# A change to a kernel

A Trainium2 kernel in raw Bass. Each change is traced through the code before it is run; then its result is given, and at the end why.

## The inputs

From the reference program:

~~~python
kernel_name = 'mk_conv_preact_d2_conv_nhwc768_r2_3e757d'
~~~

The reference program's inputs, by name, type and shape:

~~~text
x: float32 [4, 32, 32, 384]
L0_conv_in_proj_w: float32 [384, 384]
L0_conv_conv_w: float32 [192, 1, 3, 3]
L0_conv_conv_b: float32 [192]
L0_conv_x_proj_w: float32 [4, 56, 192]
L0_conv_dt_projs_w: float32 [4, 192, 24]
L0_conv_dt_projs_b: float32 [4, 192]
L0_conv_A_logs: float32 [768, 16]
L0_conv_Ds: float32 [768]
L0_conv_out_norm_g: float32 [192]
L0_conv_out_norm_b: float32 [192]
L0_conv_out_proj_w: float32 [384, 192]
L1_conv_router_w: float32 [4, 384]
L1_conv_router_b: float32 [4]
L1_conv_fc1_w: float32 [4, 96, 384]
L1_conv_fc1_b: float32 [4, 96]
L1_conv_fc2_w: float32 [4, 384, 96]
L1_conv_fc2_b: float32 [4, 384]
~~~

## The kernel

This version passes the check below. Parts that the changes do not touch are left out, as marked.

~~~python
from contextlib import ExitStack
import concourse.bass as bass
from concourse import mybir
F32 = mybir.dt.float32
BF16 = mybir.dt.bfloat16
ALU = mybir.AluOpType
ACT = mybir.ActivationFunctionType
AX_X = mybir.AxisListType.X
P = 128
BATCH = 4
HW = 32
L = HW * HW
C = 384
NC = C // P
GN_GROUPS = 32
DI = 192
HALF = DI - P
N = 16
R = 24
DIRS = 4
KIND = 3
PAIRS = BATCH // 2
TT = L // P
PAD = HW + 2
EXPERTS = 4
HID = 96
BANK = 512
PIECES = 3
PR = 32
KEPT = ("wout", "gam", "bet", "wr", "rb", "w1", "b1", "w2", "b2", "spread", "eyeb", "wdt", "apar", "dpar", "mask", "ones")
PROJ = 4
UNITS = 4 * BATCH
CG = 3
NP = N // 2
STEPS = NP * CG
BLK = 8
RING = 4
CROWS = 3
TRIPLES = 3
LAG = 7
ROUNDS = 3
AHEAD = 2
LN2 = 0.693147
LOG_MAX = 80.0
Y_STORED = 16 * 3 * 4
def need(eng, semaphore, value):
    if isinstance(value, int) and value <= 0:
        return
    eng.wait_ge(semaphore, value)
def neighbours(chunk):
    assert C // GN_GROUPS <= P
    return [c for c in range(NC) if abs(c - chunk) <= 1]
def halves():
    return [slice(q * BANK, (q + 1) * BANK) for q in range(L // BANK)]
def unit_of(u):
    return u // 4, u // 2 % 2, u % 2
def chunks_of(u):
    order = [("Z", ch) for ch in range(4)] + [("BT", 0)]
    if u % 2 == 0:
        order += [("UT", ch) for ch in range(4)]
    return order + [("DUP", i) for i in range(2 * CG)]
CHUNK = {}
# ... lines 63 to 65 left out
def chunk_slot(what, i):
    return {"Z": 0, "BT": 4, "UT": 5, "DUP": 17}[what] + i
def u_load(b, what):
    return 3 * b + ("flat", "turned", "skip").index(what)
def load_rows(sp, d, keep, shared, u):
    b, o, s = unit_of(u)
    rows = keep["rows"]
    sp.dma_start(rows[0:R], d["xd"][b, o, 2 * PR + s * PR:2 * PR + s * PR + R]).then_inc(shared["rows_in"], 16)
    sp.dma_start(rows[PR:PR + N], d["xd"][b, o, s * PR:s * PR + N]).then_inc(shared["rows_in"], 16)
def load_u(sp, d, keep, shared, b, o):
    part = slice(b % 2 * HALF, (b % 2 + 1) * HALF)
    sp.dma_start(keep["u01"][:], d["u"][b // 2, o, b % 2]).then_inc(shared["u_in"], 16)
    for lh, q in enumerate(halves()):
        sp.dma_start(keep["u2"][lh * HALF:(lh + 1) * HALF], d["u"][b // 2, o, 2, part, q]).then_inc(shared["u_in"], 16)
def head(nc, d, keep, keep_from, shared):
    with ExitStack() as ctx:
        def sb(name, shape, dt=F32):
            return ctx.enter_context(nc.sbuf_tensor("h_" + name, shape, dt))
        def sem(name):
            return ctx.enter_context(nc.semaphore("h_" + name))
        eye, gavg = keep["eye"], keep["gavg"]
# ... lines 87 to 92 left out
        xn = sb("xn", [P, 2, NC, L])
# ... lines 94 to 107 left out
        big = [ctx.enter_context(nc.psum_tensor(f"h_big{i}", [P, L], F32)) for i in range(2)]
        pz = [ctx.enter_context(nc.psum_tensor(f"h_pz{i}", [P, BANK], F32)) for i in range(2)]
        pst = ctx.enter_context(nc.psum_tensor("h_pst", [P, BANK], F32))
        weights_in = {name: sem(f"{name}_in") for name in ("eye", "gavg", "win", "conv_p", "wx")}
# ... lines 112 to 121 left out
        xn_ready = sem("xn_ready")
# ... lines 123 to 134 left out
        U_STORED = 16 * 2 * KIND
        block = ctx.enter_context(nc.Block())
        def xd(pair, k):
            return pair * PROJ + k
        def use_t(b, c):
            return b * NC + c if b < 3 else b * NC + c + KIND
        def use_x(pair, kind):
            return 3 * NC + kind if pair == 0 else BATCH * NC + KIND + kind
        def use_p(pair, k):
            return BATCH * NC + PAIRS * KIND + xd(pair, k)
# ... lines 145 to 155 left out
            def store_z(pair):
                sp.wait_ge(z_ready, TT * (pair + 1))
                sp.dma_start(d["sz"][pair], zt[:]).then_inc(z_out, 16)
            def weights(**tiles):
                for name, t in tiles.items():
                    sp.dma_start(t[:], d[name]).then_inc(weights_in[name], 16)
# ... lines 162 to 200 left out
        def _(pe):
            pe.wait_ge(weights_in["eye"], 16)
            def big_for(use):
                if use >= 2:
                    pe.wait_ge(*emptied[use - 2])
                return big[use % 2]
            def transposes(b):
                pe.wait_ge(x_in[b], 16)
                for c in range(NC):
                    buf = big_for(use_t(b, c))
                    for t in range(TT):
                        mm = pe.transpose(buf[:, t * P:(t + 1) * P], xin[b % 2][:, t, c * P:(c + 1) * P], eye[:])
                    mm.then_inc(turned, 1)
            def averages(b, step):
# ... lines 215 to 222 left out
                else:
                    pe.wait_ge(var_stats, b + 1 if b < 2 else BATCH)
                for co in range(NC):
                    near = neighbours(co)
# ... lines 227 to 232 left out
            def in_proj_x(pair):
                pe.wait_ge(xn_ready, 2 * (pair + 1))
                pe.wait_ge(weights_in["win"], 16)
                for kind in range(KIND):
# ... lines 237 to 247 left out
            def in_proj_z(pair, tiles):
                for t in tiles:
                    i = pair * TT + t
                    need(pe, z_ready, i - 1)
                    for b in range(2):
                        for c in range(NC):
                            mm = pe.matmul(pz[i % 2][:, b * DI:(b + 1) * DI], xn[:, b, c, t * P:(t + 1) * P], win[:, c, DI:C],
                                           start=(c == 0), stop=(c == NC - 1))
                    mm.then_inc(z_done, 1)
            def x_proj(pair, tiles):
                for k in tiles:
                    o, b = k // 2, k % 2
                    src = xct if o else xc
                    pe.wait_ge(xct_ready if o else xc_ready, KIND * (pair + 1))
                    pe.wait_ge(weights_in["wx"], 16)
                    buf = big_for(use_p(pair, k))
                    rest_rows = slice(b * HALF, (b + 1) * HALF)
                    for q in halves():
                        pe.matmul(buf[:, q], wx[:, 2 * o], src[:, b, q], start=True, stop=False)
                        mm = pe.matmul(buf[:, q], wx[rest_rows, 2 * o + 1], src[rest_rows, 2, q], start=False, stop=True)
                    mm.then_inc(xd_done, 1)
# ... lines 269 to 291 left out
        def _(act):
            def copy_xt(b):
                for c in range(NC):
                    act.wait_ge(turned, b * NC + c + 1)
                    if b >= 2:
                        act.wait_ge(xt_out[b - 2], 16)
                        act.wait_ge(xn_ready, b - 1)
                    nc.scalar.copy(xt[:, b % 2, c], big[use_t(b, c) % 2][:]).then_inc(xt_ready, 1)
            def root(b):
                act.wait_ge(var_sums, b + 1 if b < 2 else BATCH)
                nc.scalar.activation(std[:, b], pst[:, (b * 2 + 1) * NC:(b * 2 + 2) * NC], ACT.Sqrt,
                                     bias=eps[:]).then_inc(std_ready, 1)
            def fill_xpad(pair, kinds):
                act.wait_ge(borders, 1)
                for kind in kinds:
                    act.wait_ge(xh_done, pair * KIND + kind + 1)
                    need(act, convolved[kind], pair * 9)
                    nc.scalar.copy(xpad[:, kind, 1:HW + 1, 1:HW + 1],
                                   big[use_x(pair, kind) % 2][:].rearrange("p (h w) -> p h w", h=HW)).then_inc(xpad_ready, 1)
            def silu_z(pair, tiles):
                for t in tiles:
                    i = pair * TT + t
                    act.wait_ge(z_done, i + 1)
                    need(act, z_out, 16 * pair)
                    nc.scalar.activation(zt[:, t], pz[i % 2][:, 0:2 * DI], ACT.Silu).then_inc(z_ready, 1)
            def silu_conv(pair, kind):
                act.wait_ge(weights_in["conv_p"], 16)
                act.wait_ge(convolved[kind], (pair + 1) * 9)
                need(act, u_out, U_STORED * pair)
                need(act, xct_ready, KIND * pair)
                need(act, xd_done, PROJ * pair)
                nc.scalar.activation(xc[:, kind], acc[:, kind], ACT.Silu, bias=conv_p[:, kind, 9:10]).then_inc(xc_ready, 1)
            def take_xd(pair, k):
                i = xd(pair, k)
                act.wait_ge(xd_done, i + 1)
                need(act, xd_out[i % 2], 16 * (i // 2))
                nc.scalar.copy(dbl[:, i % 2], big[use_p(pair, k) % 2][:]).then_inc(xd_taken, 1)
            copy_xt(0)
            copy_xt(1)
# ... lines 331 to 371 left out
        def _(dve):
            chain = ctx.enter_context(nc.semaphore("h_chain"))
            links = [0]
            def link(ins):
                links[0] += 1
                ins.then_inc(chain, 1)
                dve.wait_ge(chain, links[0])
            link(nc.vector.memset(eps[:], 1e-5))
            def channel_stats(b):
                for c in range(NC):
                    dve.wait_ge(xt_ready, b * NC + c + 1)
                    for h, q in enumerate(halves()):
                        last = nc.vector.bn_stats(st[:, c, h], xt[:, b % 2, c, q])
                    link(last)
                    last = nc.vector.bn_aggr(mv[:, b, c], st[:, c].rearrange("p a s -> p (a s)"))
                last.then_inc(chan_stats, 1)
            def about_group(b):
                dve.wait_ge(chan_stats, b + 1)
                dve.wait_ge(mean_sums, b + 1)
                link(nc.vector.tensor_copy(gmean[:, b], pst[:, b * 2 * NC:(b * 2 + 1) * NC]))
                link(nc.vector.tensor_tensor(dev[:, b], mv[:, b, :, 0], gmean[:, b], ALU.subtract))
                link(nc.vector.tensor_tensor(dev[:, b], dev[:, b], dev[:, b], ALU.mult))
                nc.vector.tensor_tensor(chan_var[:, b], mv[:, b, :, 1], dev[:, b], ALU.add).then_inc(var_stats, 1)
            def normalise(b):
                dve.wait_ge(std_ready, b + 1)
                link(nc.vector.reciprocal(rstd[:, b], std[:, b]))
                need(dve, z_done, TT * (b // 2))
                for c in range(NC):
                    last = nc.vector.tensor_scalar(xn[:, b % 2, c], xt[:, b % 2, c], gmean[:, b, c:c + 1],
                                                   rstd[:, b, c:c + 1], ALU.subtract, ALU.mult)
                last.then_inc(xn_ready, 1)
            channel_stats(0)
            about_group(0)
# ... lines 405 to 422 left out
        def _(pool):
            nc.gpsimd.memset(xpad[:], 0.0).then_inc(borders, 1)
            for pair in range(PAIRS):
                for kind in range(KIND):
                    pool.wait_ge(xc_ready, pair * KIND + kind + 1)
                    need(pool, u_out, U_STORED * pair)
                    need(pool, xd_done, PROJ * pair)
                    nc.gpsimd.tensor_copy(xct[:, kind].rearrange("p (w h) -> p h w", w=HW),
                                          xc[:, kind].rearrange("p (h w) -> p h w", h=HW)).then_inc(xct_ready, 1)
def scan(nc, d, keep, ys, shared):
    with ExitStack() as ctx:
        def sb(name, shape, dt=F32):
            return ctx.enter_context(nc.sbuf_tensor("s_" + name, shape, dt))
        def sem(name):
            return ctx.enter_context(nc.semaphore("s_" + name))
        eye, mask, rows, u01, u2, wdt = (keep[k] for k in ("eye", "mask", "rows", "u01", "u2", "wdt"))
# ... lines 439 to 454 left out
        pb = ctx.enter_context(nc.psum_tensor("s_pb", [P, 2, L], F32))
        py = ctx.enter_context(nc.psum_tensor("s_py", [P, L], F32))
        py2 = ctx.enter_context(nc.psum_tensor("s_py2", [P, BANK], F32))
        pm = ctx.enter_context(nc.psum_tensor("s_pm", [P, BANK], F32))
# ... lines 459 to 484 left out
        LAST = UNITS * STEPS
        U_LOADED, ROWS_LOADED = 16 * 3, 16 * 2
        def flow(s):
            return slice(None, None, -1) if s else slice(None)
        def tokens(t, blk):
            return t[:, blk::BLK]
        def build_d(eng, tt, u, piece, built):
            eng.wait_ge(chunk_taken, CHUNK[u, "BT", 0] + 1)
            need(eng, b_row, STEPS * (u - 1) + 6 * (piece + 1) if u else 0)
            rows_n = slice(4 * piece, 4 * piece + 4)
            shape = [P, 4 * BLK, HALF]
            tt(dd[:, rows_n].rearrange("p n k j -> p (n k) j"),
               bt[:, u % 2, rows_n].rearrange("p n k -> p (n k)").unsqueeze(2).broadcast_to(shape),
               mask[:].unsqueeze(1).broadcast_to(shape), ALU.mult).then_inc(built, 1)
        def round_cols(r):
            return slice(r * BANK, (r + 1) * BANK)
        def taken(b, o):
            return 2 * b + o
        @block.sync
        def _(sp):
            def load_crow(n):
                u = n // NP
                b, o, s = unit_of(u)
                need(sp, hc_ready, CG * (n - CROWS + 1))
                for par in range(2):
                    row = d["xd"][b, o, s * PR + N + 2 * (n % NP) + par]
                    sp.dma_start(crow[par * HALF:(par + 1) * HALF, n % CROWS], row.partition_broadcast(HALF))\
                      .then_inc(crow_in[n % CROWS], 16)
            def store_y(b, o):
                sp.wait_ge(y_taken, 2 * (taken(b, o) + 1))
                part = slice(b % 2 * HALF, (b % 2 + 1) * HALF)
                sp.dma_start(d["y"][b // 2, o, b % 2], y01[:]).then_inc(y_stored[b // 2], 16)
                for lh, q in enumerate(halves()):
                    sp.dma_start(d["y"][b // 2, o, 2, part, q], y2[lh * HALF:(lh + 1) * HALF]).then_inc(y_stored[b // 2], 16)
# ... lines 519 to 544 left out
        def _(pe):
# ... lines 546 to 574 left out
            def spread_b(u, i):
# ... lines 576 to 579 left out
                if i % 6 == 0:
                    piece = i // 6
                    pe.wait_ge(d_pool if piece % 2 else d_act, 2 * u + piece // 2 + 1)
                need(pe, h_ready, step - 1)
                for blk in range(BLK):
# ... lines 585 to 623 left out
        def _(act):
            def take_chunk(u, what, i):
# ... lines 626 to 638 left out
                if what == "DUP":
                    g, r = i // 2, i % 2
                    dst, src = dup[:, u % 2, g, r * BANK:(r + 1) * BANK], pm[:]
                nc.scalar.copy(dst, src).then_inc(chunk_taken, 1)
            def exponent(u, part):
                if part == 0:
                    act.wait_ge(chunk_taken, CHUNK[u, "Z", 3] + 1)
                    nc.scalar.activation(ez, zs, ACT.Abs).then_inc(abs_ready, 1)
                if part == 1:
                    act.wait_ge(abs_ready, u + 1)
                    nc.scalar.activation(ez, ez, ACT.Exp, scale=-1.0).then_inc(exp_ready, 1)
                if part == 2:
                    act.wait_ge(exp_ready, u + 1)
                    nc.scalar.activation(wz, ez, ACT.Identity, bias=1.0).then_inc(w_ready, 1)
            def logarithm(u, r):
                act.wait_ge(exp_ready, u + 1)
                act.wait_ge(chunk_taken, CHUNK[u, "DUP", 0])
                need(act, dt_ready, ROUNDS * u + r)
                nc.scalar.activation(pm[:], ez[:, round_cols(r)], ACT.Ln, bias=1.0).then_inc(ln_ready, 1)
            def build_rows(u, piece, lo, hi):
                if lo == 0:
                    act.wait_ge(chunk_taken, CHUNK[u, "BT", 0] + 1)
                    need(act, b_row, STEPS * (u - 1) + 6 * (piece + 1) if u else 0)
                for at in range(lo, min(hi, 4 * BLK)):
                    n, blk = 4 * piece + at // BLK, at % BLK
                    row = nc.scalar.activation(dd[:, n, blk], mask[:], ACT.Identity, scale=bt[:, u % 2, n, blk:blk + 1])
                if hi >= 4 * BLK:
                    row.then_inc(d_act, 1)
            def share(k):
                return 4 * BLK * k // 12
            def decay(step):
                u, i = step // STEPS, step % STEPS
                n, g = i // CG, i % CG
                b, o, s = unit_of(u)
                if n == 0:
                    act.wait_ge(chunk_taken, CHUNK[u, "DUP", 2 * g + 1] + 1)
                need(act, h_ready, step - RING + 1)
                col = ((o + 2 * s) * CG + g) * NP + n
                nc.scalar.activation(a[:, step % RING], dup[:, u % 2, g], ACT.Exp, scale=aneg[:, col:col + 1]).then_inc(a_ready, 1)
            def take_y(b):
                act.wait_ge(y_added, CG * NP * 4 * (b + 1))
                act.wait_ge(y_stored[b // 2], Y_STORED // 4 * (2 * (b % 2) + 1))
                nc.scalar.copy(y01[:], py[:]).then_inc(y_taken, 1)
                nc.scalar.copy(y2[:], py2[:]).then_inc(y_taken, 1)
            act.preload_act_table_set("natural_log_exp_and_others")
            act.wait_ge(amin_ready, 1)
# ... lines 685 to 724 left out
        def _(dve):
            def softplus(u, r, part):
                at = round_cols(r)
                count = ROUNDS * u + r + 1
                if part == 0:
                    dve.wait_ge(w_ready, u + 1)
                    dve.wait_ge(ln_ready, count)
                    nc.vector.scalar_tensor_tensor(pm[:], wz[:, at], -1.0, pm[:], ALU.add, ALU.subtract).then_inc(short_ready, 1)
                if part == 1:
                    dve.wait_ge(short_ready, count)
                    nc.vector.tensor_tensor(pm[:], ez[:, at], pm[:], ALU.subtract).then_inc(log_ready, 1)
                if part == 2:
                    dve.wait_ge(log_ready, count)
                    nc.vector.scalar_tensor_tensor(pm[:], ez[:, at], LN2, pm[:], ALU.mult, ALU.max).then_inc(floor_ready, 1)
                if part == 3:
                    dve.wait_ge(floor_ready, count)
                    nc.vector.scalar_tensor_tensor(zs[:, at], zs[:, at], 0.0, pm[:], ALU.max, ALU.add).then_inc(dt_ready, 1)
            def times_u(u):
                dve.wait_ge(dt_ready, ROUNDS * (u + 1))
                dve.wait_ge(chunk_taken, CHUNK[u - u % 2, "UT", 3] + 1)
                need(dve, b_row, STEPS * (u - 1))
                nc.vector.tensor_tensor(dtut[:, u % 2].rearrange("p k c -> p (k c)"), zs, ut[:].rearrange("p k c -> p (k c)"),
                                        ALU.mult).then_inc(dtu_ready, 1)
            def take_y(b):
                dve.wait_ge(y_added, CG * NP * (4 * b + 2))
                dve.wait_ge(u_in, U_LOADED * (u_load(b, "skip") + 1))
                if b:
                    dve.wait_ge(y_stored[(b - 1) // 2], Y_STORED // 4 * (2 * ((b - 1) % 2) + 2))
                nc.vector.scalar_tensor_tensor(y01[:], u01[:], dsum[:, 0:1], py[:], ALU.mult, ALU.add).then_inc(y_taken, 1)
                nc.vector.scalar_tensor_tensor(y2[:], u2[:], dsum[:, 1:2], py2[:], ALU.mult, ALU.add).then_inc(y_taken, 1)
            def step_h(step):
                s, n, g = step // STEPS % 2, step // CG, step % CG
                dve.wait_ge(b_row, step + 1)
                dve.wait_ge(a_ready, step + 1)
                need(dve, y_added, CG * (n - TRIPLES) + (2 if g < 2 else 3))
                f = flow(s)
                nc.vector.tensor_tensor_scan(h[:, step % (TRIPLES * CG), f], a[:, step % RING, f], pb[:, step % 2, f], 0.0,
                                             ALU.mult, ALU.add).then_inc(h_ready, 1)
# ... lines 763 to 784 left out
        def _(pool):
            def times_c(step):
                n = step // CG
                at = step % (TRIPLES * CG)
                if step % CG == 0:
                    pool.wait_ge(crow_in[n % CROWS], 32 * (n // CROWS + 1))
                pool.wait_ge(h_ready, step + 1)
                nc.gpsimd.tensor_tensor(h[:, at], h[:, at], crow[:, n % CROWS], ALU.mult).then_inc(hc_ready, 1)
            pool.wait_ge(shared["kept_in"], 16 * len(KEPT))
            build_d(pool, nc.gpsimd.tensor_tensor, 0, 1, d_pool)
# ... lines 795 to 801 left out
def add_orientations(eng, tt, ys, shared, pair):
    for kind in range(KIND):
        eng.wait_ge(shared["y0_in"], 16 * (pair + 1))
        eng.wait_ge(shared["y1_in"], 16 * (pair + 1))
        whole = ys["y0"][:, kind].rearrange("p (h w) -> p h w", h=HW)
        tt(whole, whole, ys["y1"][:, kind].rearrange("p (w h) -> p h w", w=HW), ALU.add).then_inc(shared["sum_ready"], 1)
def tail(nc, d, keep, ys, shared):
    with ExitStack() as ctx:
        def sb(name, shape, dt=F32):
            return ctx.enter_context(nc.sbuf_tensor("t_" + name, shape, dt))
        def sem(name):
            return ctx.enter_context(nc.semaphore("t_" + name))
        eye, gavg, wout, gam, bet, wr, rb, w1, b1, w2, b2, spread, eyeb = (
            keep[k] for k in ("eye", "gavg", "wout", "gam", "bet", "wr", "rb", "w1", "b1", "w2", "b2", "spread", "eyeb"))
        y0, y1 = ys["y0"], ys["y1"]
        yt = sb("yt", [P, TT, 2, DI])
# ... lines 818 to 833 left out
        x1 = sb("x1", [P, 2, NC, L])
        xn = sb("xn", [P, 2, NC, L])
        pr = sb("pr", [P, TT, EXPERTS])
        ex = sb("ex", [P, TT, EXPERTS])
        ge = sb("ge", [P, TT, EXPERTS])
        rank = sb("rank", [P, TT, EXPERTS])
        comb = sb("comb", [P, TT, EXPERTS])
        left = sb("left", [P, TT, EXPERTS])
        red = sb("red", [P, TT])
        parts = sb("parts", [P, TT, PIECES, PR], BF16)
        combt = sb("combt", [PIECES * PR, L], BF16)
        b2_hi = sb("b2_hi", [PIECES * PR, C], BF16)
        b2_mid = sb("b2_mid", [PIECES * PR, C], BF16)
        b2_rest = sb("b2_rest", [PIECES * PR, C])
        b2_parts = sb("b2_parts", [PIECES * PR, C], BF16)
        out = sb("out", [P, 4, C])
        big = [ctx.enter_context(nc.psum_tensor(f"t_big{i}", [P, L], F32)) for i in range(2)]
        small = [ctx.enter_context(nc.psum_tensor(f"t_small{i}", [P, BANK], F32)) for i in range(3)]
        stat = ctx.enter_context(nc.psum_tensor("t_stat", [P, BANK], F32))
        y0_in, y1_in, sum_ready = shared["y0_in"], shared["y1_in"], shared["sum_ready"]
        sz_in = sem("sz_in")
        xt_in = [sem(f"xt_in{b}") for b in range(BATCH)]
        yt_done = sem("yt_done")
        small_taken = sem("small_taken")
        ln_stat = sem("ln_stat")
        ln_std = sem("ln_std")
        yln = sem("yln")
        gate_ready = sem("gate_ready")
        back_done = sem("back_done")
        yg_ready = sem("yg_ready")
        op_done = sem("op_done")
        x1_ready = sem("x1_ready")
        stats = sem("stats")
        sums = sem("sums")
        std_ready = sem("std_ready")
        xn_ready = sem("xn_ready")
        lg_done = sem("lg_done")
        lg_ready = sem("lg_ready")
        ex_ready = sem("ex_ready")
        comb_ready = sem("comb_ready")
        ct_done = sem("ct_done")
        f1_done = sem("f1_done")
        gelu_ready = sem("gelu_ready")
        sp_done = sem("sp_done")
        hw_ready = sem("hw_ready")
        f2_done = sem("f2_done")
        b2_ready = sem("b2_ready")
        out_stored = [sem(f"out_stored{i}") for i in range(4)]
        block = ctx.enter_context(nc.Block())
        def stage(b):
            nxt = b + 1 < BATCH
            steps = [("F1", b, 1)]
            steps += [("STA", b + 1)] if nxt else []
            steps += [("CT", b)]
            steps += [("STB", b + 1)] if nxt else []
            steps += [("F1", b, 2), ("SP", b, 0), ("SP", b, 1), ("SP", b, 2)]
            steps += [("LG", b + 1), ("F1", b + 1, 0)] if nxt else []
            steps += [("F2", b, t) for t in range(TT)]
            steps += [("BK", 1, k) for k in range(KIND)] if b == 0 else []
            steps += [("OP", b + 2, c) for c in range(NC)] if b + 2 < BATCH else []
            return steps
        order = [("YT", 0, t) for t in range(TT)] + [("BK", 0, k) for k in range(KIND)]
        order += [("OP", 0, c) for c in range(NC)]
        order += [("OP", 1, 0), ("STA", 0), ("OP", 1, 1), ("STB", 0), ("OP", 1, 2)]
        order += [("YT", 1, t) for t in range(TT)]
        order += [("LG", 0), ("F1", 0, 0)]
        for b in range(BATCH):
            order += stage(b)
        large = [s for s in order if s[0] in ("BK", "OP", "F1", "SP")]
        little = [s for s in order if s[0] in ("YT", "CT", "F2")]
        def big_of(*step):
            return big[large.index(step) % 2]
        def small_of(*step):
            return small[little.index(step) % 3]
        def emptied(step):
            kind, b, i = step
            return {"BK": (yg_ready, b * KIND + i + 1), "OP": (x1_ready, b * NC + i + 1),
                    "F1": (gelu_ready, b * NC + i + 1), "SP": (hw_ready, b * NC + i + 1)}[kind]
        @block.sync
        def _(sp):
            sp.dma_start(sz[:].rearrange("p t b c -> p t (b c)"), d["sz"][0]).then_inc(sz_in, 16)
            sp.dma_start(xt[0], d["xt"][0].rearrange("c p l -> p c l")).then_inc(xt_in[0], 16)
            sp.wait_ge(shared["y_stored"][1], Y_STORED)
            sp.wait_ge(yt_done, TT)
            sp.dma_start(y0[:], d["y"][1, 0].rearrange("t p l -> p t l")).then_inc(y0_in, 16)
# ... lines 919 to 922 left out
            for b in range(BATCH):
                for t in range(TT):
                    i = b * TT + t
                    sp.wait_ge(small_taken, little.index(("F2", b, t)) + 1)
                    sp.dma_start(d["out"][b, t * P:(t + 1) * P, :], out[:, i % 4]).then_inc(out_stored[i % 4], 16)
                    if t == 0 and b + 2 < BATCH:
# ... lines 929 to 933 left out
        def _(pe):
            def y_to_tokens(pair, t):
                if t == 0:
                    pe.wait_ge(sum_ready, KIND * (pair + 1))
                for kind in range(KIND):
                    mm = pe.transpose(small_of("YT", pair, t)[:, kind * P:(kind + 1) * P], y0[:, kind, t * P:(t + 1) * P], eye[:])
                mm.then_inc(yt_done, 1)
            def gated_back(pair, kind):
                for t in range(TT):
                    if kind == 0:
                        pe.wait_ge(gate_ready, pair * TT + t + 1)
                    mm = pe.transpose(big_of("BK", pair, kind)[:, t * P:(t + 1) * P], gated[:, t, kind], eye[:])
                mm.then_inc(back_done, 1)
            def out_proj(b, c):
                pair, o = b // 2, b % 2
                r = slice(o * HALF, (o + 1) * HALF)
                pe.wait_ge(yg_ready, KIND * (pair + 1))
                for q in halves():
                    buf = big_of("OP", b, c)[:, q]
                    pe.matmul(buf, wout[:, 0, c * P:(c + 1) * P], yg[:, o, q], start=True, stop=False)
                    mm = pe.matmul(buf, wout[r, 1, c * P:(c + 1) * P], yg[r, 2, q], start=False, stop=True)
                mm.then_inc(op_done, 1)
            def average(b, step):
                pe.wait_ge(stats, 2 * b + step + 1)
                need(pe, lg_ready, b)
                for co in range(NC):
                    near = neighbours(co)
                    for ci in near:
                        rhs = mv[:, ci, 0:1] if step == 0 else chan_var[:, ci:ci + 1]
                        col = step * NC + co
                        mm = pe.matmul(stat[:, col:col + 1], gavg[:, ci * NC + co], rhs,
                                       start=(ci == near[0]), stop=(ci == near[-1]))
                mm.then_inc(sums, 1)
            def logits(b):
                pe.wait_ge(xn_ready, b + 1)
                for t in range(TT):
                    for c in range(NC):
                        mm = pe.matmul(stat[:, 64 + t * EXPERTS:64 + (t + 1) * EXPERTS], xn[:, b % 2, c, t * P:(t + 1) * P], wr[:, c],
                                       start=(c == 0), stop=(c == NC - 1))
                mm.then_inc(lg_done, 1)
            def first_layer(b, j):
                for q in halves():
                    for c in range(NC):
                        mm = pe.matmul(big_of("F1", b, j)[:, q], w1[:, c, j * P:(j + 1) * P], xn[:, b % 2, c, q],
                                       start=(c == 0), stop=(c == NC - 1))
                mm.then_inc(f1_done, 1)
            def turn_weights(b):
                pe.wait_ge(comb_ready, b + 1)
                buf = small_of("CT", b)[:].bitcast(BF16)
                for t in range(TT):
                    mm = pe.transpose(buf[0:PIECES * PR, t * P:(t + 1) * P], parts[:, t].rearrange("p a r -> p (a r)"), eyeb[:])
                mm.then_inc(ct_done, 1)
            def spread_weights(b, j):
                pe.wait_ge(small_taken, little.index(("CT", b)) + 1)
                for q in halves():
                    mm = pe.matmul(big_of("SP", b, j)[:, q], spread[:, j * P:(j + 1) * P], combt[0:PR, q], start=True, stop=True)
                mm.then_inc(sp_done, 1)
            def second_layer(b, t):
                if t == 0:
                    pe.wait_ge(hw_ready, NC * (b + 1))
                    pe.wait_ge(b2_ready, 5)
                tok = slice(t * P, (t + 1) * P)
                ps = small_of("F2", b, t)[:, 0:C]
                pe.matmul(ps, combt[:, tok], b2_parts[:], start=True, stop=False, skip_group_check=True)
                for j in range(NC):
                    pe.matmul(ps, hid[:, j, tok], w2[:, j], start=False, stop=False, skip_group_check=True)
                for c in range(NC):
                    mm = pe.matmul(ps[:, c * P:(c + 1) * P], x1[:, b % 2, c, tok], eye[:], start=False, stop=(c == NC - 1),
                                   skip_group_check=True)
                mm.then_inc(f2_done, 1)
            work = {"YT": y_to_tokens, "BK": gated_back, "OP": out_proj, "STA": lambda b: average(b, 0),
                    "STB": lambda b: average(b, 1), "LG": logits, "F1": first_layer, "CT": turn_weights,
                    "SP": spread_weights, "F2": second_layer}
            for step in order:
                if step in large and large.index(step) >= 2:
                    pe.wait_ge(*emptied(large[large.index(step) - 2]))
                if step in little and little.index(step) >= 3:
                    pe.wait_ge(small_taken, little.index(step) - 2)
                work[step[0]](*step[1:])
        @block.scalar
        def _(act):
            def take_yt(pair):
                for t in range(TT):
                    act.wait_ge(yt_done, pair * TT + t + 1)
                    need(act, gate_ready, TT * pair)
                    src = small_of("YT", pair, t)
                    nc.scalar.copy(yt[:, t, :, 0:P], src[:, 0:2 * P].rearrange("p (b c) -> p b c", b=2))
                    nc.scalar.copy(yt[:, t, :, P:DI], src[:, 2 * P:3 * P].rearrange("p (b c) -> p b c", b=2)).then_inc(small_taken, 1)
            def root_ln(pair):
                act.wait_ge(ln_stat, pair + 1)
                nc.scalar.activation(ln_r[:], ln_mv[:, :, :, 1], ACT.Sqrt, bias=eps[:]).then_inc(ln_std, 1)
            def take_back(pair):
                need(act, op_done, 2 * NC * pair)
                for kind in range(KIND):
                    act.wait_ge(back_done, pair * KIND + kind + 1)
                    nc.scalar.copy(yg[:, kind], big_of("BK", pair, kind)[:]).then_inc(yg_ready, 1)
            def root(b):
                act.wait_ge(sums, 2 * b + 2)
                nc.scalar.activation(std[:], stat[:, NC:2 * NC], ACT.Sqrt, bias=eps[:]).then_inc(std_ready, 1)
            def exp_logits(b):
                act.wait_ge(lg_ready, b + 1)
                nc.scalar.activation(ex[:], pr[:], ACT.Exp).then_inc(ex_ready, 1)
            def gelu(b, j):
                act.wait_ge(f1_done, NC * b + j + 1)
                if j == 0:
                    need(act, f2_done, TT * b)
                    act.wait_ge(x1_ready, 2 * NC)
                nc.scalar.activation(hid[:, j], big_of("F1", b, j)[:], ACT.Gelu, bias=b1[:, j:j + 1]).then_inc(gelu_ready, 1)
            def take_weights(b):
                act.wait_ge(ct_done, b + 1)
                nc.scalar.copy(combt[:], small_of("CT", b)[0:PIECES * PR].bitcast(BF16)).then_inc(small_taken, 1)
            def take_out(b, tiles):
                for t in tiles:
                    i = b * TT + t
                    act.wait_ge(f2_done, i + 1)
                    need(act, out_stored[i % 4], 16 * (i // 4))
                    nc.scalar.copy(out[:, i % 4], small_of("F2", b, t)[:, 0:C]).then_inc(small_taken, 1)
            take_yt(0)
            root_ln(0)
            take_back(0)
            root(0)
            take_yt(1)
            exp_logits(0)
            gelu(0, 0)
            for b in range(BATCH):
                nxt = b + 1 < BATCH
                gelu(b, 1)
                take_weights(b)
                if nxt:
                    root(b + 1)
                gelu(b, 2)
                take_out(b, range(3))
                if b == 0:
                    root_ln(1)
                take_out(b, range(3, 6))
                if nxt:
                    exp_logits(b + 1)
                take_out(b, range(6, TT))
                if nxt:
                    gelu(b + 1, 0)
                if b == 0:
                    take_back(1)
        @block.gpsimd
        def _(pool):
            def gate(pair):
                pool.wait_ge(sz_in, 16 * (pair + 1))
                need(pool, back_done, KIND * pair)
                for t in range(TT):
                    pool.wait_ge(yln, pair * TT + t + 1)
                    nc.gpsimd.tensor_tensor(gated[:, t, 0:2], yt[:, t, :, 0:P], sz[:, t, :, 0:P], ALU.mult)
                    nc.gpsimd.tensor_tensor(gated[:, t, 2].rearrange("p (b c) -> p b c", b=2), yt[:, t, :, P:DI], sz[:, t, :, P:DI],
                                            ALU.mult).then_inc(gate_ready, 1)
            gate(0)
            add_orientations(pool, nc.gpsimd.tensor_tensor, ys, shared, 1)
            gate(1)
        @block.vector
        def _(dve):
            chain = ctx.enter_context(nc.semaphore("t_chain"))
            links = [0]
            def link(ins):
                links[0] += 1
                ins.then_inc(chain, 1)
                dve.wait_ge(chain, links[0])
            V = nc.vector
            def ln_stats(pair):
                for t in range(TT):
                    dve.wait_ge(small_taken, little.index(("YT", pair, t)) + 1)
                    for b in range(2):
                        last = V.bn_stats(ln_st[:, t, b], yt[:, t, b])
                link(last)
                for t in range(TT):
                    for b in range(2):
                        last = V.bn_aggr(ln_mv[:, t, b], ln_st[:, t, b])
                last.then_inc(ln_stat, 1)
# ... lines 1108 to 1122 left out
            def residual(b, c):
                dve.wait_ge(xt_in[b], 16)
                need(dve, f2_done, TT * (b - 1))
                dve.wait_ge(op_done, NC * b + c + 1)
                V.tensor_tensor(x1[:, b % 2, c], xt[b == 1][:, c], big_of("OP", b, c)[:], ALU.add).then_inc(x1_ready, 1)
                dve.wait_ge(x1_ready, NC * b + c + 1)
                for h, q in enumerate(halves()):
                    last = V.bn_stats(st[:, c, h], x1[:, b % 2, c, q])
                link(last)
                last = V.bn_aggr(mv[:, c], st[:, c].rearrange("p a s -> p (a s)"))
                if c == NC - 1:
                    last.then_inc(stats, 1)
            def group_means(b):
                dve.wait_ge(stats, 2 * b + 1)
                dve.wait_ge(sums, 2 * b + 1)
                link(V.tensor_copy(gmean[:], stat[:, 0:NC]))
                link(V.tensor_tensor(dev[:], mv[:, :, 0], gmean[:], ALU.subtract))
                link(V.tensor_tensor(dev[:], dev[:], dev[:], ALU.mult))
                V.tensor_tensor(chan_var[:], mv[:, :, 1], dev[:], ALU.add).then_inc(stats, 1)
            def normalise(b):
                dve.wait_ge(std_ready, b + 1)
                link(V.reciprocal(rstd[:], std[:]))
                need(dve, f1_done, NC * (b - 1))
                for c in range(NC):
                    last = V.tensor_scalar(xn[:, b % 2, c], x1[:, b % 2, c], gmean[:, c:c + 1], rstd[:, c:c + 1], ALU.subtract, ALU.mult)
                last.then_inc(xn_ready, 1)
            def route(b):
                def wide(x):
                    return x.unsqueeze(2).broadcast_to([P, TT, EXPERTS])
                dve.wait_ge(lg_done, b + 1)
                lg = stat[:, 64:64 + TT * EXPERTS].rearrange("p (t e) -> p t e", e=EXPERTS)
                link(V.tensor_tensor(pr[:], lg, rb[:].unsqueeze(1).broadcast_to([P, TT, EXPERTS]), ALU.add))
                link(V.tensor_reduce(red[:], pr[:], AX_X, ALU.max))
                V.tensor_tensor(pr[:], pr[:], wide(red[:]), ALU.subtract).then_inc(lg_ready, 1)
# ... lines 1157 to 1160 left out
                link(V.memset(rank[:], 0.0))
                for gap in range(1, EXPERTS):
                    m = EXPERTS - gap
                    link(V.tensor_tensor(ge[:, :, 0:m], pr[:, :, 0:m], pr[:, :, gap:EXPERTS], ALU.is_ge))
                    link(V.tensor_tensor(rank[:, :, gap:EXPERTS], rank[:, :, gap:EXPERTS], ge[:, :, 0:m], ALU.add))
                    link(V.tensor_tensor(rank[:, :, 0:m], rank[:, :, 0:m], ge[:, :, 0:m], ALU.subtract))
                    link(V.tensor_scalar(rank[:, :, 0:m], rank[:, :, 0:m], 1.0, None, ALU.add))
# ... lines 1168 to 1173 left out
                need(dve, ct_done, b)
                E4 = EXPERTS
                link(V.tensor_copy(parts[:, :, 0, 0:E4], comb[:]))
                link(V.tensor_tensor(left[:], comb[:], parts[:, :, 0, 0:E4], ALU.subtract))
# ... lines 1178 to 1181 left out
            def weigh(b, j):
                dve.wait_ge(gelu_ready, NC * b + j + 1)
                dve.wait_ge(sp_done, NC * b + j + 1)
                V.tensor_tensor(hid[:, j], hid[:, j], big_of("SP", b, j)[:], ALU.mult).then_inc(hw_ready, 1)
            def split_b2():
                V.tensor_copy(b2_hi[:], b2[:]).then_inc(b2_ready, 1)
                dve.wait_ge(b2_ready, 1)
                V.tensor_tensor(b2_rest[:], b2[:], b2_hi[:], ALU.subtract).then_inc(b2_ready, 1)
                dve.wait_ge(b2_ready, 2)
                V.tensor_copy(b2_mid[:], b2_rest[:]).then_inc(b2_ready, 1)
                dve.wait_ge(b2_ready, 3)
                V.tensor_tensor(b2_parts[:], b2_rest[:], b2_mid[:], ALU.subtract).then_inc(b2_ready, 1)
                dve.wait_ge(b2_ready, 4)
                V.tensor_copy(b2_parts[0:PR], b2_hi[0:PR])
                V.tensor_copy(b2_parts[PR:2 * PR], b2_mid[PR:2 * PR]).then_inc(b2_ready, 1)
            link(V.memset(eps[:], 1e-5))
            ln_stats(0)
# ... lines 1199 to 1223 left out
def kept(nc, ctx, d):
    def sb(name, shape, dt=F32):
        return ctx.enter_context(nc.sbuf_tensor("k_" + name, shape, dt))
    keep = dict(
        eye=sb("eye", [P, P]), eyeb=sb("eyeb", [P, P], BF16), gavg=sb("gavg", [P, NC * NC, P]),
        wout=sb("wout", [P, 2, C]),
        gam=sb("gam", [P, DI]), bet=sb("bet", [P, DI]), wr=sb("wr", [P, NC, EXPERTS]), rb=sb("rb", [P, EXPERTS]),
        w1=sb("w1", [P, NC, C]), b1=sb("b1", [P, NC]), w2=sb("w2", [P, NC, C]), b2=sb("b2", [PIECES * PR, C]),
        spread=sb("spread", [PR, C], BF16),
    )
    keep["area"] = sb("area", [P, BLK, L])
    keep["rows"] = sb("rows", [2 * PR, L])
    keep["ones"] = keep["rows"][R:R + 1]
    keep["u01"] = sb("u01", [P, L])
    keep["u2"] = sb("u2", [P, BANK])
    keep["wdt"] = sb("wdt", [R + 1, DIRS, DI])
    keep["apar"] = sb("apar", [P, DIRS * STEPS])
    keep["dpar"] = sb("dpar", [P, 2, DIRS])
    keep["mask"] = sb("mask", [P, HALF])
    from_dram = dict(wout=d["wout"], gam=d["ln_g"].partition_broadcast(P), bet=d["ln_b"].partition_broadcast(P), wr=d["wr"],
                     rb=d["rb"].partition_broadcast(P), w1=d["w1"], b1=d["b1"], w2=d["w2"], b2=d["b2"], spread=d["spread"],
                     eyeb=d["eyeb"], wdt=d["wdt"], apar=d["apar"], dpar=d["dpar"], mask=d["mask"], ones=d["ones"])
    return keep, from_dram
def bass_vision_mamba_moe(nc, x, eye, win, wx, gavg, conv_p, ones, wdt, apar, dpar, mask, wout, ln_g, ln_b, wr, rb, w1, b1, w2, b2, spread, eyeb, out):
    def scratch(name, shape, dt=F32):
        return nc.dram_tensor("scratch_" + name, shape, dt, kind="Internal").ap()
    d = dict(
        x=x.rearrange("b h w c -> b (h w) c"), eye=eye, win=win, wx=wx, gavg=gavg, conv_p=conv_p, ones=ones, wdt=wdt,
        apar=apar, dpar=dpar, mask=mask, wout=wout, ln_g=ln_g, ln_b=ln_b, wr=wr, rb=rb, w1=w1, b1=b1, w2=w2, b2=b2, spread=spread, eyeb=eyeb,
        out=out.rearrange("b h w c -> b (h w) c"),
# ... lines 1254 to 1256 left out
    with ExitStack() as ctx:
        keep, keep_from = kept(nc, ctx, d)
        def sem(name):
            return ctx.enter_context(nc.semaphore(name))
# ... lines 1261 to 1267 left out
        def sb(name, shape):
            return ctx.enter_context(nc.sbuf_tensor("y_" + name, shape, F32))
# ... lines 1270 to 1272 left out
def lay_out(np, a):
# ... lines 1274 to 1279 left out
    def by_kind(w):
        w = np.moveaxis(w, -1, 0)
        return np.stack([w[0:P], w[0:P], np.concatenate([w[P:], w[P:]])])
# ... lines 1283 to 1288 left out
        for rows in (slice(0, HALF), slice(HALF, P)):
# ... lines 1290 to 1316 left out
    b2[:, 0:PIECES * EXPERTS] = np.tile(a["L1_conv_fc2_b"], (PIECES, 1))
# ... lines 1318 to 1320 left out
    spread[0:PIECES * EXPERTS] = np.tile(np.arange(EXPERTS)[:, None] == e[None, :], (PIECES, 1))
# ... lines 1322 to 1324 left out
_INS = ["x", "eye", "win", "wx", "gavg", "conv_p", "ones", "wdt", "apar", "dpar", "mask", "wout", "ln_g", "ln_b", "wr", "rb", "w1", "b1", "w2",
        "b2", "spread", "eyeb"]
def kernel(**inputs):
# ... lines 1328 to 1336 left out
    for name in _INS:
        a = _np.ascontiguousarray(laid[name])
        arrays[f"in_{name}_dram"] = a
        args.append(nc.dram_tensor(f"in_{name}_dram", a.shape, _mybir.dt.from_np(a.dtype), kind="ExternalInput").ap())
    args.append(nc.dram_tensor("out_0_dram", (BATCH, HW, HW, C), F32, kind="ExternalOutput").ap())
# ... lines 1342 to 1345 left out
~~~

## The check

Each version is built for the chip and then run in the instruction-level simulator with its race detector on. The run must end, and the outputs must be finite and agree with the reference within bounds. A version can fail by a data race, a semaphore race, a deadlock, NaN or inf, wrong values, a read of memory that it has not written, or a refusal by the build. The simulator fills memory that was never written with NaN and refuses most reads of bytes that still belong to an earlier tile.

## Change 1, to the kernel above

~~~diff
--- before.py
+++ after.py
@@ -847,6 +847,7 @@
         b2_rest = sb("b2_rest", [PIECES * PR, C])
         b2_parts = sb("b2_parts", [PIECES * PR, C], BF16)
         out = sb("out", [P, 4, C])
+        lrow = keep["rows"][0:PR + EXPERTS, 0:BANK]
         big = [ctx.enter_context(nc.psum_tensor(f"t_big{i}", [P, L], F32)) for i in range(2)]
         small = [ctx.enter_context(nc.psum_tensor(f"t_small{i}", [P, BANK], F32)) for i in range(3)]
         stat = ctx.enter_context(nc.psum_tensor("t_stat", [P, BANK], F32))
@@ -867,6 +868,8 @@
         sums = sem("sums")
         std_ready = sem("std_ready")
         xn_ready = sem("xn_ready")
+        lr_done = sem("lr_done")
+        lg_half = sem("lg_half")
         lg_done = sem("lg_done")
         lg_ready = sem("lg_ready")
         ex_ready = sem("ex_ready")
@@ -887,7 +890,7 @@
             steps += [("CT", b)]
             steps += [("STB", b + 1)] if nxt else []
             steps += [("F1", b, 2), ("SP", b, 0), ("SP", b, 1), ("SP", b, 2)]
-            steps += [("LG", b + 1), ("F1", b + 1, 0)] if nxt else []
+            steps += [("LR", b + 1), ("F1", b + 1, 0), ("LG", b + 1)] if nxt else []
             steps += [("F2", b, t) for t in range(TT)]
             steps += [("BK", 1, k) for k in range(KIND)] if b == 0 else []
             steps += [("OP", b + 2, c) for c in range(NC)] if b + 2 < BATCH else []
@@ -896,11 +899,11 @@
         order += [("OP", 0, c) for c in range(NC)]
         order += [("OP", 1, 0), ("STA", 0), ("OP", 1, 1), ("STB", 0), ("OP", 1, 2)]
         order += [("YT", 1, t) for t in range(TT)]
-        order += [("LG", 0), ("F1", 0, 0)]
+        order += [("LR", 0), ("F1", 0, 0), ("LG", 0)]
         for b in range(BATCH):
             order += stage(b)
         large = [s for s in order if s[0] in ("BK", "OP", "F1", "SP")]
-        little = [s for s in order if s[0] in ("YT", "CT", "F2")]
+        little = [s for s in order if s[0] in ("YT", "CT", "F2", "LR")]
         def big_of(*step):
             return big[large.index(step) % 2]
         def small_of(*step):
@@ -964,12 +967,23 @@
                         mm = pe.matmul(stat[:, col:col + 1], gavg[:, ci * NC + co], rhs,
                                        start=(ci == near[0]), stop=(ci == near[-1]))
                 mm.then_inc(sums, 1)
+            def logit_rows(b):
+                pe.wait_ge(xn_ready, b + 1)
+                buf = small_of("LR", b)
+                for c in range(NC):
+                    for k, q in enumerate(halves()):
+                        mm = pe.matmul(buf[k * PR:k * PR + EXPERTS], wr[:, c], xn[:, b % 2, c, q], start=(c == 0), stop=(c == NC - 1))
+                mm.then_inc(lr_done, 1)
             def logits(b):
-                pe.wait_ge(xn_ready, b + 1)
+                pe.wait_ge(small_taken, little.index(("LR", b)) + 1)
                 for t in range(TT):
-                    for c in range(NC):
-                        mm = pe.matmul(stat[:, 64 + t * EXPERTS:64 + (t + 1) * EXPERTS], xn[:, b % 2, c, t * P:(t + 1) * P], wr[:, c],
-                                       start=(c == 0), stop=(c == NC - 1))
+                    k, at = t // (TT // 2), t % (TT // 2) * P
+                    mine = slice(k * PR, k * PR + EXPERTS)
+                    mm = pe.matmul(stat[:, 64 + t * EXPERTS:64 + (t + 1) * EXPERTS], lrow[mine, at:at + P], eye[mine, mine],
+                                   start=True, stop=True)
+                    if t == TT // 2 - 1:
+                        mm.then_inc(lg_half, 1)
+                        pe.wait_ge(lg_half, b + 1)
                 mm.then_inc(lg_done, 1)
             def first_layer(b, j):
                 for q in halves():
@@ -1002,7 +1016,7 @@
                                    skip_group_check=True)
                 mm.then_inc(f2_done, 1)
             work = {"YT": y_to_tokens, "BK": gated_back, "OP": out_proj, "STA": lambda b: average(b, 0),
-                    "STB": lambda b: average(b, 1), "LG": logits, "F1": first_layer, "CT": turn_weights,
+                    "STB": lambda b: average(b, 1), "LR": logit_rows, "LG": logits, "F1": first_layer, "CT": turn_weights,
                     "SP": spread_weights, "F2": second_layer}
             for step in order:
                 if step in large and large.index(step) >= 2:
@@ -1030,6 +1044,12 @@
             def root(b):
                 act.wait_ge(sums, 2 * b + 2)
                 nc.scalar.activation(std[:], stat[:, NC:2 * NC], ACT.Sqrt, bias=eps[:]).then_inc(std_ready, 1)
+            def take_rows(b):
+                act.wait_ge(lr_done, b + 1)
+                need(act, lg_done, b)
+                buf = small_of("LR", b)
+                nc.scalar.copy(lrow[0:EXPERTS], buf[0:EXPERTS])
+                nc.scalar.copy(lrow[PR:PR + EXPERTS], buf[PR:PR + EXPERTS]).then_inc(small_taken, 1)
             def exp_logits(b):
                 act.wait_ge(lg_ready, b + 1)
                 nc.scalar.activation(ex[:], pr[:], ACT.Exp).then_inc(ex_ready, 1)
@@ -1053,6 +1073,7 @@
             take_back(0)
             root(0)
             take_yt(1)
+            take_rows(0)
             exp_logits(0)
             gelu(0, 0)
             for b in range(BATCH):
@@ -1062,6 +1083,8 @@
                 if nxt:
                     root(b + 1)
                 gelu(b, 2)
+                if nxt:
+                    take_rows(b + 1)
                 take_out(b, range(3))
                 if b == 0:
                     root_ln(1)
~~~

### Trace

1. The diff, hunk by hunk.
- `lrow`: a view of `keep["rows"][0:36, 0:512]`, fp32 SBUF.
- New semaphores `lr_done`, `lg_half`.
- `stage`: `LG` becomes `LR`, `F1(b+1,0)`, `LG`.
- The prologue gets the same order; `LR` joins `little`, shifting `small` slots and `small_taken` targets.
- `logit_rows`: matmuls into `small_of("LR", b)`, partitions 0:4 and 32:36. `logits`: reads `lrow` and `eye[mine, mine]`, writes `stat[:, 64:96]`, uses `lg_half`.
- `work` gains `LR`.
- `take_rows`: two ScalarE copies into `lrow`, one `small_taken` increment.
- `take_rows(0)` follows `take_yt(1)`.
- `take_rows(b + 1)` follows `gelu(b, 2)`.

2. New `little` indices: YT0 0-7, YT1 8-15, LR0 16, CT0 17, LR1 18, F2(0) 19-26, CT1 27, LR2 28, F2(1) 29-36, CT2 37, LR3 38, F2(2) 39-46, CT3 47, F2(3) 48-55. Do ScalarE's `small_taken` increments follow that order? They run take_yt 1-16, take_rows(0) 17, take_weights(0) 18, take_rows(1) 19, take_out(0) 20-27, take_weights(1) 28, take_rows(2) 29, and on to take_weights(3) 48, take_out(3) 49-56. Each step's increment is index + 1. The printed waits use `little.index`, so they move along. Slot reuse: LR1 takes slot 0 after `small_taken >= 16`, which frees YT(1,7); LR0 takes slot 1 after 14, freeing YT(1,5); LR3 takes slot 2 after 36, freeing index 35.

3. Shapes and operands. `logit_rows`: lhsT `wr[:, c]` is [128, 4], rhs [128, 512], output [4, 512] fp32, exactly one 2 KiB bank, starting at partition 0 or 32. `logits`: lhsT `lrow[mine, at:at+P]` is [4, 128], rhs `eye[mine, mine]` is the 4x4 identity, both starting at partition 0 or 32. t=0 gives k=0, at=0; t=3 gives at=384; t=4 gives k=1, at=0, token 512; t=7 gives k=1, at=384. Output column e of tile t is logit e of token t*128+p, the old layout. The copies read PSUM on ScalarE and keep their partitions. No new memory is allocated.

4. Do the interleaved groups clear each other? The order is (c0,k0,start), (c0,k1,start), (c1,k0), (c1,k1), (c2,k0), (c2,k1). The Trainium skill, "PSUM — Partial Sum Buffer", states that a starting matmul clears the bits of the bank only on the quadrants it writes, and that groups in different quadrants are independent. k0 is quadrant 0, k1 quadrant 1, so both sums accumulate. They are column tiles of the same rows, which may share a bank. The same page warns about different row tiles writing one bank: t=0-3 use rows 0:4, t=4-7 rows 32:36, both into `stat`. `mm.then_inc(lg_half, 1)` on t=3 and `pe.wait_ge(lg_half, b + 1)` separate them; one increment per b gives values 1 to 4. The increment of `lg_done` sits on t=7, a different matmul.

5. `lrow` accesses. Only partitions 0:4 and 32:36 are read, and both are written by `take_rows` first. The increment sits on the second copy, on a FIFO ScalarE queue, as in `take_yt`; `logits(1)` waits for 19. Overwrite for b=1: `need(act, lg_done, 1)` waits for all of LG(0). The `ones` row 24 is untouched. The lines that order the tail block after the scan's reads of `rows` are left out.

6. Removed wait: `logits` loses `xn_ready >= b + 1`. It moves to `logit_rows`, which still precedes `F1(b,0)`, so `first_layer` keeps its cover. Overwriting `xn` waits on `f1_done`, and F1(b,0) follows LR(b) with matmuls completing in order.

7. Bank `stat`. LG(b+1) formerly followed `xn_ready >= b + 2`; it now follows `small_taken`, from take_rows, after `lr_done`, after the same `xn_ready`. `root(b+1)` and `group_means` reads precede normalise, so they are complete. Route(b)'s read is covered by `need(pe, lg_ready, b + 1)` in `average(b+1)`, earlier on TensorE. That chain holds.

8. Bank of LR against late readers: `take_rows` starts after `lr_done`, and the next writer of the slot (F2(0,0) index 19 for LR0) waits `small_taken >= 17`. Nothing overlaps.

9. Deadlock in the prologue? `large` runs BK0 0-2, OP0 3-5, OP1 6-8, F1(0,0) 9, F1(0,1) 10. The step now before LG(0) is F1(0,0), which waits on `emptied(OP(1,1))`, `x1_ready >= 5`, from VectorE's residual(1,1). If route(0), which waits `lg_done >= 1`, came before residual(1,1) on VectorE, a cycle would form. VectorE's call order (lines 1199 to 1223) is left out. The printed `order` places OP(1,1) between STA0 and STB0, which points to residual(1,1) ahead of route(0) but does not show it. ScalarE: take_rows(0) needs LR0, which needs `small_taken >= 14` and `xn_ready >= 1`; take_yt(1) precedes it. exp_logits(0) needs LG(0), which needs 17, delivered by take_rows(0) just before.

10. Deadlock in stage b? F1(1,0) waits on `emptied` two large steps back, SP(0,1): `hw_ready >= 2`, from weigh(0,1). It now stands before LG(1), so VectorE must run weigh(0,1) before route(1). The passing code forces this: route(1) contains a wait for the exponent `ex_ready`, exp_logits(1) follows `take_out(0, range(3))` on ScalarE, those need F2(0,0), which waits `hw_ready >= 3`. So all weigh(0,·) precede the finish of route(1); only a route split into parts in the omitted lines could place its first half earlier, and the printed `route(b)` takes no part argument. The `ex_ready` wait itself lies in omitted lines 1157 to 1160, so this rests on the printed pairing `lg_ready` to `ex_ready`.

11. ScalarE in stage 0: gelu(0,2) needs F1(0,2), before LR1 on TensorE. take_rows(1) needs LR1, behind SP(0,0..2). SP(0,0) waits `gelu_ready >= 2` and `small_taken >= 18`; SP(0,1) waits `gelu_ready >= 3` from gelu(0,2); SP(0,2) waits `hw_ready >= 1`, as before. LR1 waits `xn_ready >= 2`, the wait LG(1) had at this place. All come from work ahead of take_rows(1). gelu(1,0) stays late, and nothing before F2(0) needs it: F1(1,1) is in the next stage. In stage 3 `nxt` is false, with no LR and no take_rows.

12. Semaphore races. `lr_done`, `lg_half` and `lg_done` have TensorE alone as producer, `small_taken` ScalarE alone, each once per step, so every wait value has one meeting increment.

13. Weighing. No printed line gives a fault. The riskiest new access is the second row tile writing `stat` at t=4, closed by `pe.wait_ge(lg_half, b + 1)`; next is the `lrow` overwrite, closed by `need(act, lg_done, b)`. What remains open is the simulator's treatment of two interleaved groups in one tile, on which the Trainium skill does not say anything beyond the hardware rule, and the unseen prologue order on VectorE. The forecast is a pass.

Verdict before the run: it passes the check (chance of passing: 77 in 100).

### Result

The version passed the check. It also gave the right result on a Trainium2 chip.

## Why change 1 passed

A near version failed with a data race:

~~~text
PsumBankConflict: PSUM bank conflict (core 0): PE WRITE(t_stat) and the earlier PE WRITE(t_stat) both use PSUM bank 7, partitions 0-31, and nothing orders them: the earlier instruction is PE instruction #15494 and engine PE is only synchronized with PE instructions through #15484. PSUM collision: two Tensor Engine matmuls from different row tiles (stationary operands at SBUF partitions 0 and 32, tiling mode 32x128) write the same PSUM bank quadrant (partitions 0-127 and 0-127) without ordering. The PE array runs different row tiles of one tiling mode concurrently; on trn2 this is NRT error 1004 (PSUM_COLLISION) at 4 or more fp32 columns per matmul and silently wrong sums at 1-2 columns.
[cut]
~~~

From that version to this one:

~~~diff
--- before.py
+++ after.py
@@ -870,4 +870,5 @@
         xn_ready = sem("xn_ready")
         lr_done = sem("lr_done")
+        lg_half = sem("lg_half")
         lg_done = sem("lg_done")
         lg_ready = sem("lg_ready")
@@ -981,4 +982,7 @@
                     mm = pe.matmul(stat[:, 64 + t * EXPERTS:64 + (t + 1) * EXPERTS], lrow[mine, at:at + P], eye[mine, mine],
                                    start=True, stop=True)
+                    if t == TT // 2 - 1:
+                        mm.then_inc(lg_half, 1)
+                        pe.wait_ge(lg_half, b + 1)
                 mm.then_inc(lg_done, 1)
             def first_layer(b, j):
~~~

The weakest place is `logits`. Tiles t=0-3 take `lrow[mine, at:at + P]` from partitions 0:4, tiles t=4-7 from partitions 32:36, so they are two row tiles, and all eight write the one bank of `stat`. The Trainium skill, "PSUM — Partial Sum Buffer", states that different row tiles may not use one bank at the same time and that software must order them; it measured error 1004 from 4 fp32 columns per matmul, and these write `EXPERTS` = 4. Message and page agree.

The near version lacks only `lg_half`. Its message names two TensorE writes to `t_stat` with stationary operands at partitions 0 and 32: a k=1 matmul against a k=0 one, since `average`, the only other writer of `stat`, has 128-partition stationary operands from `gavg`. Here `mm.then_inc(lg_half, 1)` sits on t=3, and `pe.wait_ge(lg_half, b + 1)` holds t=4 until it completes; matmuls complete in order, so t=0-2 are done too. The old `logits` needed no such wait: every stationary operand was a 128-partition slice of `xn`.

The way back is covered as well. After t=7 the next write to `stat` is `average`, behind `need(pe, lg_ready, b)`, and `lg_ready` follows `lg_done`. In `logit_rows` the interleaved groups write quadrants 0 and 1, which that page calls independent. The chip run gave the right result.

The trace in hindsight. Step 4 decided it: it found the two row tiles writing `stat` and the `lg_half` wait between them. Step 2 is right on the slot-reuse waits: "after `small_taken >= 16`, which frees YT(1,7)". Value 16 is YT(1,7)'s increment, and the code waits `little.index(step) - 2`: LR1 (18) gives 16, LR0 (16) gives 14, LR3 (38) gives 36, so the numbers stand on recount, as does step 8's 17. Steps 5, 9 and 10 rested on left-out lines (block ordering, VectorE's call order, the `ex_ready` wait). The pass settles these: no deadlock, no race on `rows`, and the simulator accepts the interleaved groups.

To carry over. When a change makes consecutive matmuls of one tiling mode take their stationary operands from different 32-partition starts of SBUF, check whether they write the same PSUM bank and quadrant, and if they do, look for a completion increment and a wait on TensorE itself, or an explicit drain, at the switch of row tile.
